# A change to a kernel

A Trainium2 kernel in raw Bass. Each change is traced through the code before it is run; then its result is given, and at the end why.

## The inputs

The reference program's inputs, by name, type and shape:

~~~text
x: float32 [8, 2048, 64]
adj: float32 [8, 2048, 2048]
nodemask: float32 [8, 2048]
L0_gnn_U: float32 [2048, 16]
L0_gnn_w_scale: float32 []
L1_gnn_W0: float32 [64, 128]
L1_gnn_b0: float32 [128]
L1_gnn_W1: float32 [128, 128]
L1_gnn_b1: float32 [128]
L1_gnn_W2: float32 [128, 128]
L1_gnn_b2: float32 [128]
L1_gnn_Wout: float32 [128, 64]
L1_gnn_bout: float32 [64]
L2_gnn_weight: float32 [64, 64]
L2_gnn_bias: float32 [64]
L3_gnn_weight: float32 [64, 64]
L3_gnn_bias: float32 [64]
L3_gnn_gamma: float32 [64]
L3_gnn_beta: float32 [64]
~~~

## The kernel

This version passes the check below. Parts that the changes do not touch are left out, as marked.

~~~python
import concourse.bass as bass
from concourse import mybir
from contextlib import ExitStack
F32 = mybir.dt.float32
F16 = mybir.dt.float16
BF16 = mybir.dt.bfloat16
ALU = mybir.AluOpType
ACT = mybir.ActivationFunctionType
AX = mybir.AxisListType
P = 128
B, N, C, H = 8, 2048, 64, 128
T = N // P
TP = T // 2
W = 512
HALF = T // 2
Q = N // W
TQ = W // P
R = 16
NC_ = T * C
LAYERS = 3
LN_EPS = 1e-5
DEG_EPS = 1e-12
BN_EPS = 1e-5
NORM_FLOOR = 1e-12
def build(nc, x_in, adj, mask_in, ut, wscale, w0, w1, w2, wout, l2w, l3w, b0, b1, b2, bout, l2b, l3b,
          gamma, beta, ident_in, fold_in, pick_in, out):
    ctx = ExitStack()
    with ctx:
        def sb(name, shape, dt=F32):
            return ctx.enter_context(nc.sbuf_tensor(name, shape, dt))
        def sem(name):
            return ctx.enter_context(nc.semaphore(name))
        def sems(name, n):
            return [sem(f"{name}{i}") for i in range(n)]
        y_all = nc.dram_tensor("y_all", (B, P, NC_), F32).ap()
        x3_all = nc.dram_tensor("x3_all", (B, P, NC_), F32).ap()
# ... lines 37 to 78 left out
        w0row = rows[:, 0, 0:H]
        tmp = rows[:, :, :].rearrange("p a w -> p (a w)")
        sq = gate[:, :, :].rearrange("p a w -> p (a w)")
        k_slot = pair[:, :, :, :].rearrange("p s h n -> p s (h n)").bitcast(F32)
        acc = ctx.enter_context(nc.psum_tensor("acc", [P, Q, W], F32))
        side = ctx.enter_context(nc.psum_tensor("side", [P, 2, 2, W], F32))
        turn, uu = side[:, :, 0, :], side[:, :, 1, :]
        u_in = sem("u_in")
        consts_in = sem("consts_in")
        const_made = sem("const_made")
        b0_in = sem("b0_in")
        u_step = sem("u_step")
        u_rounded = sem("u_rounded")
        col_in = sems("col_in", Q)
        row_in = sems("row_in", Q)
        x_in_done = sem("x_in_done")
        turned = sems("turned", Q)
        uu_done = sems("uu_done", Q)
        at_hi = sems("at_hi", Q)
        at_lo = sems("at_lo", Q)
        row_used = sems("row_used", Q)
        gated = sems("gated", Q)
        k_done = sems("k_done", Q)
        k_summed = sem("k_summed")
        k_used = sems("k_used", Q)
        row_hi = sems("row_hi", Q)
        row_lo = sems("row_lo", Q)
        deg_sum = sem("deg_sum")
        deg_done = sem("deg_done")
        d_done = sem("d_done")
        v_done = sem("v_done")
        slot_used = sems("slot_used", 2)
        at_used = sem("at_used")
        prod = sem("prod")
        evac = sem("evac")
        proj = sem("proj")
        hid_mm = sem("hid_mm")
        msg_mm = sem("msg_mm")
        msg_f = sem("msg_f")
        msg_hi = sem("msg_hi")
        msg_lo = sem("msg_lo")
        agg = sem("agg")
        relu = sem("relu")
        wd_done = sem("wd_done")
        e_scaled = sem("e_scaled")
        y_masked = sem("y_masked")
        y_summed = sem("y_summed")
        y_shift = sem("y_shift")
        y_diff = sem("y_diff")
        y_diff2 = sem("y_diff2")
        y_diff2m = sem("y_diff2m")
        y_stats = sem("y_stats")
        e_sum = sem("e_sum")
        res_step = sem("res_step")
        res_done = sem("res_done")
        cent_sum = sem("cent_sum")
        cent_mean = sem("cent_mean")
        cent_x = sem("cent_x")
        e_sq = sem("e_sq")
        e_var = sem("e_var")
        e_veps = sem("e_veps")
        e_inverse = sem("e_inverse")
        e_newton = sem("e_newton")
        e_rstd = sem("e_rstd")
        e_x = sem("e_x")
        x_hi = sem("x_hi")
        x_lo = sem("x_lo")
        y_bias = sem("y_bias")
        y_sq = sem("y_sq")
        y_var = sem("y_var")
        y_floor = sem("y_floor")
        y_rstd = sem("y_rstd")
        y_done = sem("y_done")
        y_out = sem("y_out")
        x3_out = sem("x3_out")
        fy_in = sems("fy_in", B)
        fx_in = sems("fx_in", B)
        f_dve = sem("f_dve")
        sums_ready = sem("sums_ready")
        sums_mm = sem("sums_mm")
        var_inverse = sem("var_inverse")
        var_root = sem("var_root")
        shift_ready = sem("shift_ready")
        z_scaled = sem("z_scaled")
        z_shifted = sem("z_shifted")
        z_masked = sem("z_masked")
        z_step = sem("z_step")
        z_mean = sem("z_mean")
        z_centred = sem("z_centred")
        z_sq = sem("z_sq")
        z_var = sem("z_var")
        z_inverse = sem("z_inverse")
        z_root = sem("z_root")
        z_newton = sem("z_newton")
        z_out = sem("z_out")
        f_out = sem("f_out")
        csum = part[:, 0, :]
        all_ones = w2s
        EPI = 3
        HC = HALF * C
        def half(ap, h):
            return ap[:, h * HC:(h + 1) * HC]
        def tiles(ap, h):
            return half(ap, h).rearrange("p (t c) -> p t c", c=C)
        def spread(ap, h):
            return ap[:, h * HALF:(h + 1) * HALF].unsqueeze(2).broadcast_to([P, HALF, C])
        def over_tiles(ap, n, w):
            return ap.unsqueeze(1).broadcast_to([P, n, w])
        def at_q(part_, i, q):
            return at[:, part_, bass.ds(i, 1), q * W:(q + 1) * W].rearrange("p a w -> p (a w)")
        def natural(e, h):
            bank = acc[:, h, :] if e == 3 else turn[:, h, :]
            return bank.rearrange("p (t c) -> p t c", c=C)
        def ring_block(s, q):
            return row_ring[:, q, :] if s == 0 else col_ring[:, q, :, :].rearrange("p t c -> p (t c)")
        PRODS = Q - 1 + Q
        N_CONSTS = 6 + 6 + 2 + 5 + 1 + 1
        W0_STEP = 8
        U_STEPS = W0_STEP + 3 * 4 + 3
        MEANS, INVERSE, ROOT, NEWTON = [9 * C + k * 2 * T for k in range(4)]
        OPEN = 1
        OPEN_K = 2
        def start_at_one(eng, *opened):
            for s in opened:
                eng.sem_inc(s, OPEN)
        block = ctx.enter_context(nc.Block())
        @block.sync
        def _(sp):
            def blocks(b, i, col_free, row_free):
                for q in range(Q):
                    for free, count in col_free:
                        sp.wait_ge(free[q], count)
                    sp.dma_start(col_ring[:, q, :, :],
                                 adj[bass.ds(b, 1), q * W:(q + 1) * W, bass.ds(i * P, P)]
                                 .rearrange("a (t p) c -> p (a t) c", p=P)).then_inc(col_in[q], 16)
                    for free, count in row_free:
                        sp.wait_ge(free[q], count)
                    sp.dma_start(row_ring[:, q, :], row_block(b, i, q)).then_inc(row_in[q], 16)
            def row_block(b, i, q):
                return adj[bass.ds(b, 1), bass.ds(i * P, P), q * W:(q + 1) * W].rearrange("a p c -> p (a c)")
            for dst, src in ((ident, ident_in), (fold, fold_in), (w1s, w1), (w2s, w2), (wouts, wout), (mask, mask_in)):
                sp.dma_start(dst[:, :], src).then_inc(consts_in, 16)
            for h in range(2):
                sp.dma_start(w0s[h * C:(h + 1) * C, :], w0).then_inc(consts_in, 16)
                sp.dma_start(l2ws[h * C:(h + 1) * C, :], l2w).then_inc(consts_in, 16)
                sp.dma_start(l3ws[h * C:(h + 1) * C, :], l3w).then_inc(consts_in, 16)
            for n, v in enumerate((b1, b2)):
                sp.dma_start(bias[:, n, :], v.partition_broadcast(P)).then_inc(consts_in, 16)
            for n, v in enumerate((bout, l2b, l3b, gamma, beta)):
                sp.dma_start(cbias[:, n, :], v.partition_broadcast(P)).then_inc(consts_in, 16)
            sp.dma_start(wsc[:, :], wscale.partition_broadcast(P)).then_inc(consts_in, 16)
            sp.dma_start(w0row, w0[C - 1, :].partition_broadcast(P)).then_inc(consts_in, 16)
            with sp.Fori(0, B) as b:
                last = [(row_lo, b * T + OPEN)]
                blocks(b, 0, last, last)
                sp.wait_ge(x3_out, (b + 1) * 16)
                sp.wait_ge(x_lo, b * 6 + OPEN)
                sp.dma_start(x[:, :], x_in[bass.ds(b, 1), :, :].rearrange("a p n -> p (a n)")).then_inc(x_in_done, 16)
                with sp.Fori(1, T) as i:
                    blocks(b, i, [(turned, b * T + i + OPEN)], [(row_used, b * T + i + OPEN)])
                for s in range(2):
                    for q in range(Q):
                        sp.wait_ge((row_used if s == 0 else turned)[q], (b + 1) * T + OPEN)
                        sp.dma_start(ring_block(s, q), row_block(b, s, q)).then_inc((row_in if s == 0 else col_in)[q], 16)
                with sp.Fori(1, TP) as jj:
                    for s in range(2):
                        for q in range(Q):
                            sp.wait_ge(row_lo[q], b * T + jj * 2 + s - 1 + OPEN)
                            sp.dma_start(ring_block(s, q), row_block(b, jj * 2 + s, q))\
                              .then_inc((row_in if s == 0 else col_in)[q], 16)
            yf = at[:, 0, 0:8, :].rearrange("p a n -> p (a n)").bitcast(F32)
            xf = at[:, 0, 8:16, :].rearrange("p a n -> p (a n)").bitcast(F32)
            sp.wait_ge(y_out, 16 * (B + 1))
            sp.wait_ge(x3_out, 16 * (B + 1))
            sp.wait_ge(at_used, B * T + T)
            for b in range(B):
                sp.dma_start(yf[:, b * NC_:(b + 1) * NC_], y_all[b]).then_inc(fy_in[b], 16)
            for b in range(B):
                sp.dma_start(xf[:, b * NC_:(b + 1) * NC_], x3_all[b]).then_inc(fx_in[b], 16)
            for b in range(B):
                sp.wait_ge(z_out, b + 1)
                sp.dma_start(out[b], xf[:, b * NC_:(b + 1) * NC_]).then_inc(f_out, 16)
            sp.wait_ge(f_out, 16 * B)
        @block.tensor
        def _(pe):
            def unit(b, i, q):
                n = b * T + i
                pe.wait_ge(col_in[q], (b * (T + TP) + i + 1) * 16)
                before, more = (q + 2) % Q, int(q >= 2)
                pe.wait_ge(at_lo[before], n + more + OPEN)
                for t in range(TQ):
                    mm = nc.tensor.transpose(turn[:, q % 2, t * P:(t + 1) * P], col_ring[:, q, t, :], ident[:, :])
                mm.then_inc(turned[q], 1)
                pe.wait_ge(gated[before], n + more + OPEN)
                nc.tensor.matmul(uu[:, q % 2, :], ul[:, bass.ds(i * P, P)], ur[:, q * W:(q + 1) * W],
                                 start=True, stop=True).then_inc(uu_done[q], 1)
            def k_product(n, s, q, first=False, last=False):
                pe.wait_ge(v_done, n + 1)
                mm = nc.tensor.matmul(acc[0:C, q, :], v[:, s, :], k_slot[:, s, q * W:(q + 1) * W],
                                      start=first, stop=last)
                mm.then_inc(k_used[q], 1)
            def project(e, weights, c):
                k = C if e == 0 else P
                for t in range(c * TQ, (c + 1) * TQ):
                    mm = nc.tensor.matmul(natural(e, t // HALF)[:, t % HALF, :], ht[0:k, t * P:(t + 1) * P],
                                          weights, start=True, stop=True)
                if c % 2:
                    mm.then_inc(proj, 1)
            def project_all(e, b, weights):
                for c in range(Q):
                    pe.wait_ge(evac, (b * 4 + e) * Q + (Q if e == 3 else c + 1))
                    project(e, weights, c)
            def hidden(b, c):
                pe.wait_ge(evac, (b * 4 + 1) * Q + c + 1)
                nc.tensor.matmul(uu[:, c % 2, :], w0s[:, :], ht[:, c * W:(c + 1) * W], start=True, stop=True)\
                  .then_inc(hid_mm, 1)
            def messages(b, k, c):
                pe.wait_ge(relu, (b * LAYERS + k - 1) * Q + c + 1)
                n = (b * 2 + k - 1) * Q + c
                if k > 1 or c >= 2:
                    pe.wait_ge(msg_f, n - 1)
                for t in range(TQ):
                    a = (c * TQ + t) * P
                    mm = nc.tensor.matmul(turn[:, c % 2, t * H:(t + 1) * H], ht[:, a:a + P], (w1s, w2s)[k - 1][:, :],
                                          start=True, stop=True)
                mm.then_inc(msg_mm, 1)
            def agg_step(b, k, c, j, start=False, stop=False):
                s = k - 1
                hi = pair[:, s, 0, bass.ds(j * P, P)]
                lo = pair[:, s, 1, bass.ds(j * P, P)]
                nc.tensor.matmul(acc[:, c, :], hi, at_q(0, j, c), start=start, stop=False)
                nc.tensor.matmul(acc[:, c, :], hi, at_q(1, j, c), start=False, stop=False)
                return nc.tensor.matmul(acc[:, c, :], lo, at_q(0, j, c), start=False, stop=stop)
            def aggregate(b, k, c):
                agg_step(b, k, c, 0, start=True)
                with pe.Fori(1, T - 1, 2) as j:
                    agg_step(b, k, c, j)
                    agg_step(b, k, c, j + 1)
                agg_step(b, k, c, T - 1, stop=True).then_inc(agg, 1)
            def aggregate_tiles(b, k, c, g):
                for j in range(g * TQ, (g + 1) * TQ):
                    mm = agg_step(b, k, c, j, start=(j == 0), stop=(j == T - 1))
                if g == Q - 1:
                    mm.then_inc(agg, 1)
            def first_aggregates(b, k, between):
                for g in range(2):
                    pe.wait_ge(msg_lo, (b * 2 + k - 1) * Q + g + 1)
                    aggregate_tiles(b, k, 0, g)
                    for step in between[g]:
                        step()
                for g in range(2):
                    aggregate_tiles(b, k, 1, g)
                for g in range(2, Q):
                    pe.wait_ge(msg_lo, (b * 2 + k - 1) * Q + g + 1)
                    for c in range(2):
                        aggregate_tiles(b, k, c, g)
            def x_step(i, c, h, start=False, stop=False):
                xi = xs[:, bass.ds(i, 1), :].rearrange("p a c -> p (a c)")
                return nc.tensor.matmul(acc[:, c, :], xi, at_q(h, i, c), start=start, stop=stop)
            def x_steps(c, lo, hi):
                for k in range(2):
                    x_step(lo, c + k, 0, start=(lo == 0))
                    x_step(lo, c + k, 1)
                with pe.Fori(lo + 1, min(hi, T - 1)) as i:
                    for k in range(2):
                        x_step(i, c + k, 0)
                        x_step(i, c + k, 1)
                if hi == T:
                    for k in range(2):
                        x_step(T - 1, c + k, 0)
                        x_step(T - 1, c + k, 1, stop=True).then_inc(agg, 1)
            def row_product(b, i, s, first=False, last=False):
                for q in range(Q):
                    pe.wait_ge(row_lo[q], b * T + i + 1 + OPEN)
                    for h in range(2):
                        mm = nc.tensor.matmul(acc[:, q, :], xs[:, bass.ds(i, 1), :].rearrange("p a c -> p (a c)"),
                                              pair[:, s, h, q * W:(q + 1) * W],
                                              start=(first and h == 0), stop=(last and h == 1))
                    if last and q < Q - 1:
                        mm.then_inc(prod, 1)
                mm.then_inc(slot_used[s], 1)
            def at_product(i, first=False):
                for q in range(Q):
                    x_step(i, q, 0, start=first)
                    mm = x_step(i, q, 1)
                mm.then_inc(at_used, 1)
            def at_products(lo, hi):
                with pe.Fori(lo, hi) as i:
                    at_product(i)
            def layer_3(b, more):
                pe.wait_ge(x_lo, b * 6 + 5 + OPEN)
                at_product(0, first=True)
                for k in range(2 * Q):
                    if more:
                        if k == 1:
                            pe.wait_ge(e_sum, (b + 1) * 2 * EPI)
                        unit(b + 1, k // Q, k % Q)
                    if k == 2 * Q - 1:
                        pe.wait_ge(x_lo, b * 6 + 6 + OPEN)
                    at_product(1 + k)
                at_products(2 * Q + 1, T)
                for t in range(T):
                    mm = nc.tensor.matmul(acc[:, t // TQ, t % TQ * P:(t % TQ + 1) * P], xs[:, t, :], ident16[:, :],
                                          start=False, stop=(t % TQ == TQ - 1))
                    if t % TQ == TQ - 1:
                        mm.then_inc(prod, 1)
                if more:
                    for q in range(2):
                        unit(b + 1, 2, q)
                project_all(3, b, l3ws[:, :])
                if more:
                    two_stripes(b + 1, 1, first=True)
            def two_stripes(b, jj, first=False, wait_y=True):
                n = b * T + jj * 2
# ... lines 393 to 404 left out
            def layers_0_to_2(b):
                n = b * T
                with pe.Fori(2, TP) as jj:
                    two_stripes(b, jj)
                for q in range(1, Q):
                    k_product(n + T - 2, 0, q)
                for q in range(Q):
                    k_product(n + T - 1, 1, q, last=True)
                pe.wait_ge(at_lo[3], (b + 1) * T + OPEN)
                project_all(0, b, fold[:, :])
                if type(b) is int and b == 0:
                    pe.wait_ge(u_step, U_STEPS)
                pe.wait_ge(x_lo, b * 6 + 1 + OPEN)
                pe.wait_ge(gated[3], (b + 1) * T + OPEN)
                x_steps(0, 0, HALF)
                pe.wait_ge(x_lo, b * 6 + 2 + OPEN)
                x_steps(0, HALF, T)
                x_steps(2, 0, HALF)
                hidden(b, 0)
                hidden(b, 1)
                x_steps(2, HALF, HALF + 3)
                messages(b, 1, 0)
                messages(b, 1, 1)
                x_steps(2, HALF + 3, T)
                first_aggregates(b, 1, [[lambda: hidden(b, 2), lambda: hidden(b, 3)],
                                        [lambda: messages(b, 1, 2), lambda: messages(b, 1, 3)]])
                aggregate(b, 1, 2)
                messages(b, 2, 0)
                messages(b, 2, 1)
                aggregate(b, 1, 3)
                messages(b, 2, 2)
                first_aggregates(b, 2, [[lambda: messages(b, 2, 3)], []])
                aggregate(b, 2, 2)
                pe.wait_ge(msg_f, (b + 1) * 2 * Q)
                for c in range(Q):
                    if c == 2:
                        aggregate(b, 2, 3)
                    pe.wait_ge(relu, (b * LAYERS + 2) * Q + c + 1)
                    project(1, wouts[:, :], c)
                pe.wait_ge(x_lo, b * 6 + 3 + OPEN)
                row_product(b, 0, 0, first=True)
                row_product(b, 1, 1)
                with pe.Fori(1, TP // 2) as jj:
                    row_product(b, jj * 2, 0)
                    row_product(b, jj * 2 + 1, 1)
                pe.wait_ge(x_lo, b * 6 + 4 + OPEN)
                row_product(b, HALF, 0)
                row_product(b, HALF + 1, 1)
                with pe.Fori(TP // 2 + 1, TP - 1) as jj:
                    row_product(b, jj * 2, 0)
                    row_product(b, jj * 2 + 1, 1)
                row_product(b, T - 2, 0)
                row_product(b, T - 1, 1, last=True)
                project_all(2, b, l2ws[:, :])
            start_at_one(pe, *turned, *slot_used)
            for used in k_used:
                pe.sem_inc(used, OPEN_K)
# ... lines 462 to 468 left out
            layers_0_to_2(0)
            with pe.Fori(1, B) as b:
                layer_3(b - 1, True)
                layers_0_to_2(b)
# ... lines 473 to 479 left out
        def _(act):
            def head(b, i, q):
                n = b * T + i
                act.wait_ge(turned[q], n + 1 + OPEN)
                if q == 0:
                    act.wait_ge(at_used, n + 1)
                nc.scalar.activation(at_q(0, i, q), turn[:, q % 2, :], ACT.Copy).then_inc(at_hi[q], 1)
                act.wait_ge(uu_done[q], n + 1)
                act.wait_ge(k_done[(q + 2) % Q], n + int(q >= 2) + OPEN)
                nc.scalar.activation(gate[:, q % 2, :], uu[:, q % 2, :], ACT.Sigmoid).then_inc(gated[q], 1)
            def k_sum(n, s, q):
                act.wait_ge(k_done[q], n + 1 + OPEN)
                k = k_slot[:, s, q * W:(q + 1) * W]
                nc.scalar.activation(k, k, ACT.Copy, accum_out=part[:, s, q:q + 1]).then_inc(k_summed, 1)
            def pair_of_stripes(b, jj, last):
                for s in range(2):
                    i = jj * 2 + s
                    head(b, i, 1)
                    head(b, i, 2)
                    k_sum(b * T + i, s, 0)
                    head(b, i, 3)
                    if not (last and s == 1):
                        head(b, i + 1, 0)
                    k_sum(b * T + i, s, 2)
            def squares(b, e, h):
                act.wait_ge(e_sum, b * 2 * EPI + 2 * e + h + 1)
                nc.scalar.activation(half(sq, h), half(tmp, h), ACT.Square).then_inc(e_sq, 1)
            def root(b, e, h):
                r = slice(h * HALF, (h + 1) * HALF)
                act.wait_ge(e_inverse, b * 2 * EPI + 2 * e + h + 1)
                nc.scalar.activation(rstd[:, 1, r], rstd[:, 0, r], ACT.Sqrt).then_inc(e_rstd, 1)
            def x_high(b, e, h):
                keep = C - 1 if e == 0 else C
                act.wait_ge(e_x, b * 2 * EPI + 2 * e + h + 1)
                nc.scalar.activation(xs[:, h * HALF:(h + 1) * HALF, 0:keep], tiles(x, h)[:, :, 0:keep], ACT.Copy)\
                  .then_inc(x_hi, 1)
            def norm_steps(b, e, h):
                squares(b, e, h)
                root(b, e, h)
                x_high(b, e, h)
# ... lines 520 to 533 left out
            def rectify(b, k, c):
                if k == 0:
                    act.wait_ge(hid_mm, b * Q + c + 1)
                else:
                    act.wait_ge(agg, (b * LAYERS + k) * Q + c + 1)
                nc.scalar.activation(ht[:, c * W:(c + 1) * W], uu[:, c % 2, :] if k == 0 else acc[:, c, :],
                                     ACT.Relu).then_inc(relu, 1)
            def message_high(b, k, c):
                act.wait_ge(msg_f, (b * 2 + k - 1) * Q + c + 1)
                nc.scalar.activation(pair[:, k - 1, 0, c * W:(c + 1) * W], rows[:, c % 2, :], ACT.Copy).then_inc(msg_hi, 1)
            def row_high(b, jj, s, q):
                act.wait_ge((row_in if s == 0 else col_in)[q], (b * (T + TP) + T + jj + 1) * 16)
                if q == 0:
                    act.wait_ge(agg, (b * LAYERS + 2 + s) * Q)
                    act.wait_ge(slot_used[s], b * TP + jj + OPEN)
                nc.scalar.activation(pair[:, s, 0, q * W:(q + 1) * W], ring_block(s, q), ACT.Copy).then_inc(row_hi[q], 1)
            def stats(b):
                act.wait_ge(y_diff, b + 1)
                nc.scalar.activation(sq, sq, ACT.Square).then_inc(y_diff2, 1)
            def layers_0_to_2(b, with_stats=False):
                with act.Fori(2, TP - 1) as jj:
                    pair_of_stripes(b, jj, False)
                pair_of_stripes(b, TP - 1, True)
                nc.scalar.activation(warm[:, :], ones[:, 0:1], ACT.Sqrt)
                for c in range(Q):
                    evacuate(b, 0, c)
                for h in range(2):
                    norm_steps(b, 0, h)
                for c in range(0, Q, 2):
                    evacuate(b, 1, c)
                    evacuate(b, 1, c + 1)
                    rectify(b, 0, c)
                    rectify(b, 0, c + 1)
                    message_high(b, 1, c)
                    message_high(b, 1, c + 1)
                rectify(b, 1, 0)
                rectify(b, 1, 1)
                if with_stats:
                    stats(b - 1)
                rectify(b, 1, 2)
                message_high(b, 2, 0)
                message_high(b, 2, 1)
                rectify(b, 1, 3)
                message_high(b, 2, 2)
                message_high(b, 2, 3)
                for q in range(Q):
                    row_high(b, 0, 0, q)
                rectify(b, 2, 0)
                rectify(b, 2, 1)
                norm_steps(b, 1, 0)
                rectify(b, 2, 2)
                rectify(b, 2, 3)
                for q in range(Q):
                    row_high(b, 0, 1, q)
                squares(b, 1, 1)
                row_high(b, 1, 0, 0)
                row_high(b, 1, 0, 1)
                root(b, 1, 1)
                row_high(b, 1, 0, 2)
                row_high(b, 1, 0, 3)
                row_high(b, 1, 1, 0)
                x_high(b, 1, 1)
                for q in range(1, Q):
                    row_high(b, 1, 1, q)
                with act.Fori(2, TP) as jj:
                    for s in range(2):
                        for q in range(Q):
                            row_high(b, jj, s, q)
                for c in range(Q):
                    evacuate(b, 2, c)
                for h in range(2):
                    norm_steps(b, 2, h)
                act.dma_start(x3_all[bass.ds(b, 1), :, :].rearrange("a p n -> p (a n)"), x[:, :]).then_inc(x3_out, 16)
            def layer_3(b, more):
                if more:
                    nc.scalar.activation(warm[:, :], ones[:, 0:1], ACT.Sigmoid)
                    head(b + 1, 0, 0)
                    pair_of_stripes(b + 1, 0, True)
                for c in range(Q):
                    evacuate(b, 3, c)
                if more:
                    head(b + 1, 2, 0)
                for h in range(2):
                    act.wait_ge(y_bias, b * 2 + h + 1 + OPEN)
                    nc.scalar.activation(half(tmp, h), half(y, h), ACT.Square).then_inc(y_sq, 1)
                if more:
                    pair_of_stripes(b + 1, 1, False)
                act.wait_ge(y_done, b * 2 + 2)
                act.dma_start(y_all[bass.ds(b, 1), :, :].rearrange("a p n -> p (a n)"), y[:, :]).then_inc(y_out, 16)
# ... lines 623 to 640 left out
            layers_0_to_2(0)
            with act.Fori(1, B) as b:
                layer_3(b - 1, True)
                layers_0_to_2(b, True)
# ... lines 645 to 650 left out
            def z_squares(b):
                act.wait_ge(z_centred, b + 1)
                nc.scalar.activation(sqf[:, b * NC_:(b + 1) * NC_], xf[:, b * NC_:(b + 1) * NC_], ACT.Square)\
                  .then_inc(z_sq, 1)
# ... lines 655 to 663 left out
        def _(dve):
            def unit(b, jj, s, q, first=False):
# ... lines 666 to 672 left out
                k = k_slot[:, s, q * W:(q + 1) * W]
                nc.vector.tensor_tensor(k, row_ring[:, q, :], turn[:, q % 2, :], ALU.add).then_inc(row_used[q], 1)
                nc.vector.tensor_tensor(at_q(1, i, q), turn[:, q % 2, :], at_q(0, i, q), ALU.subtract)\
                  .then_inc(at_lo[q], 1)
                if q % 2:
                    dve.wait_ge(row_used[q], n + 1 + OPEN)
                    dve.wait_ge(gated[q], n + 1 + OPEN)
                    nc.vector.scalar_tensor_tensor(k, k, 1.0, gate[:, 1, :], ALU.mult, ALU.mult,
                                                   accum_out=part[:, s, q:q + 1]).then_inc(k_done[q], 1)
            def degree(n, s):
                for q in (1, 3):
                    dve.wait_ge(k_done[q], n + 1 + OPEN)
                dve.wait_ge(k_summed, (n + 1) * 2)
                nc.vector.tensor_reduce(deg[:, s, 0:1], part[:, s, :], AX.X, ALU.add).then_inc(deg_sum, 1)
                dve.wait_ge(deg_sum, n + 1)
                nc.vector.tensor_scalar(deg[:, s, 1:2], deg[:, s, 0:1], 0.5, DEG_EPS, ALU.mult, ALU.max)\
                  .then_inc(deg_done, 1)
            u = [0]
            def u_next(ins):
                u[0] += 1
                ins.then_inc(u_step, 1)
                dve.wait_ge(u_step, u[0])
            def mean_x(b):
                dve.wait_ge(x_in_done, (b + 1) * 16)
                nc.vector.tensor_reduce(mean[:, :], x[:, :].rearrange("p (t c) -> p t c", c=C), AX.X, ALU.add)\
                  .then_inc(cent_sum, 1)
                dve.wait_ge(cent_sum, b + 1)
                nc.vector.tensor_scalar(mean[:, :], mean[:, :], -1.0 / C, None, ALU.mult).then_inc(cent_mean, 1)
                dve.wait_ge(cent_mean, b + 1)
            def norm(b, e, rows_between=False):
                nth = b * 2 * EPI + 2 * e + 1
                def scaled(h):
                    dve.wait_ge(proj, b * 8 + 2 * e + h + 1)
                    if e == 0:
                        nc.vector.tensor_tensor(tiles(tmp, h), natural(e, h), spread(wd, h), ALU.mult).then_inc(e_scaled, 1)
                    elif e == 1:
                        m = mask[:, bass.ds(b * T + h * HALF, HALF)].unsqueeze(2).broadcast_to([P, HALF, C])
                        nc.vector.tensor_tensor(tiles(tmp, h), natural(e, h), m, ALU.mult).then_inc(e_scaled, 1)
                def summed(h):
                    if e < 2:
                        dve.wait_ge(e_scaled, b * 4 + 2 * e + h + 1)
                    if e == 0:
                        dve.wait_ge(cent_x, b + 1)
                    elif h == 0:
                        dve.wait_ge(res_done, b * 2 + e)
                    nc.vector.tensor_tensor(half(tmp, h), half(tmp, h) if e < 2 else turn[:, h, :], half(x, h),
                                            ALU.add).then_inc(e_sum, 1)
                def variance(h):
                    r = rstd[:, 0, h * HALF:(h + 1) * HALF]
                    dve.wait_ge(e_sq, nth + h)
                    nc.vector.tensor_reduce(r, tiles(sq, h), AX.X, ALU.add).then_inc(e_var, 1)
                    dve.wait_ge(e_var, nth + h)
                    nc.vector.tensor_scalar(r, r, 1.0 / C, LN_EPS, ALU.mult, ALU.add).then_inc(e_veps, 1)
                    dve.wait_ge(e_veps, nth + h)
                    nc.vector.reciprocal(r, r).then_inc(e_inverse, 1)
                def deviation(h):
                    root = rstd[:, 1, h * HALF:(h + 1) * HALF]
                    other = mean[:, h * HALF:(h + 1) * HALF]
                    dve.wait_ge(e_rstd, nth + h)
                    step = 3 * (nth + h - 1)
                    nc.vector.reciprocal(other, root).then_inc(e_newton, 1)
                    dve.wait_ge(e_newton, step + 1)
                    nc.vector.tensor_tensor(other, other, rstd[:, 0, h * HALF:(h + 1) * HALF], ALU.mult).then_inc(e_newton, 1)
                    dve.wait_ge(e_newton, step + 2)
                    nc.vector.tensor_tensor(root, root, other, ALU.add).then_inc(e_newton, 1)
                def normed(h):
                    dve.wait_ge(e_newton, 3 * (nth + h))
                    nc.vector.scalar_tensor_tensor(tiles(x, h), tiles(tmp, h), 0.5, spread(rstd[:, 1, :], h), ALU.mult,
                                                   ALU.mult).then_inc(e_x, 1)
                def low(h):
                    keep = C - 1 if e == 0 else C
                    s = slice(h * HALF, (h + 1) * HALF)
                    if e == 0:
                        nc.vector.memset(xs[:, s, C - 1:C], 1.0)
                        nc.vector.memset(xs[:, s, P - 1:P], 0.0)
                    dve.wait_ge(x_hi, b * 6 + 2 * e + h + 1)
                    nc.vector.tensor_tensor(xs[:, s, C:C + keep], tiles(x, h)[:, :, 0:keep], xs[:, s, 0:keep],
                                            ALU.subtract).then_inc(x_lo, 1)
                scaled(0)
                summed(0)
                variance(0)
                deviation(0)
                normed(0)
                if e == 0:
                    scaled(1)
                low(0)
                if rows_between:
                    for q in range(Q):
                        row_low(b, 1, 1, q)
                if e > 0:
                    scaled(1)
                summed(1)
                if rows_between:
                    row_low(b, 2, 0, 0)
                    row_low(b, 2, 0, 1)
                variance(1)
                if rows_between:
                    row_low(b, 2, 0, 2)
                    row_low(b, 2, 0, 3)
                deviation(1)
                normed(1)
                if rows_between:
                    row_low(b, 3, 1, 0)
                low(1)
                if rows_between:
                    for q in range(1, Q):
                        row_low(b, 3, 1, q)
            def message(b, k, c):
                n = (b * 2 + k - 1) * Q + c
                dve.wait_ge(msg_mm, n + 1)
                nc.vector.tensor_tensor(rows[:, c % 2, :].rearrange("p (t h) -> p t h", h=H),
                                        turn[:, c % 2, :].rearrange("p (t h) -> p t h", h=H),
                                        over_tiles(bias[:, k - 1, :], TQ, H), ALU.add).then_inc(msg_f, 1)
                dve.wait_ge(msg_f, n + 1)
                dve.wait_ge(msg_hi, n + 1)
                cols = slice(c * W, (c + 1) * W)
                nc.vector.tensor_tensor(pair[:, k - 1, 1, cols], rows[:, c % 2, :], pair[:, k - 1, 0, cols],
                                        ALU.subtract).then_inc(msg_lo, 1)
            def row_low(b, i, s, q):
                dve.wait_ge(row_hi[q], b * T + i + 1)
                cols = slice(q * W, (q + 1) * W)
                nc.vector.tensor_tensor(pair[:, s, 1, cols], ring_block(s, q), pair[:, s, 0, cols], ALU.subtract)\
                  .then_inc(row_lo[q], 1)
            def stripe(b, jj, s, first=False, start=False):
                unit(b, jj, s, 0, first=first)
                if not start:
                    degree(b * T + jj * 2 + s - 1, 1 - s)
                for q in range(1, Q):
                    unit(b, jj, s, q)
            def y_sums(b):
                dve.wait_ge(y_masked, b + 1)
                sums = y_sum[:, bass.ds(b * C, C)]
                nc.vector.tensor_reduce(sums, sq.rearrange("p (t c) -> p c t", c=C), AX.X, ALU.add).then_inc(y_summed, 1)
                dve.wait_ge(y_summed, b + 1)
                nc.vector.scalar_tensor_tensor(y_mean, sums, -1.0, over[:, bass.ds(b, 1)].broadcast_to([P, C]),
                                               ALU.mult, ALU.mult).then_inc(y_shift, 1)
            def y_squares(b):
                sq_tiles = sq.rearrange("p (t c) -> p t c", c=C)
                dve.wait_ge(y_diff2, b + 1)
                nc.vector.tensor_tensor(sq_tiles, sq_tiles, mask[:, bass.ds(b * T, T)].unsqueeze(2).broadcast_to([P, T, C]),
                                        ALU.mult).then_inc(y_diff2m, 1)
                dve.wait_ge(y_diff2m, b + 1)
                nc.vector.tensor_reduce(y_sqs[:, bass.ds(b * C, C)], sq.rearrange("p (t c) -> p c t", c=C), AX.X, ALU.add)\
                  .then_inc(y_stats, 1)
            def finish_weights():
                for w in (wouts[:, :], l2ws[:, :], cbias[:, 0, :], cbias[:, 1, :]):
                    u_next(nc.vector.tensor_reduce(csum[:, 0:1], w, AX.X, ALU.add))
                    u_next(nc.vector.tensor_scalar(csum[:, 1:2], csum[:, 0:1], -1.0 / C, None, ALU.mult))
                    u_next(nc.vector.tensor_scalar(w, w, csum[:, 1:2], None, ALU.add))
                u_next(nc.vector.tensor_reduce(count[:, :], mask[:, :].rearrange("p (b t) -> p b t", t=T), AX.X, ALU.add))
                u_next(nc.vector.tensor_scalar(over[:, :], count[:, :], 1.0, None, ALU.max))
                u_next(nc.vector.reciprocal(over[:, :], over[:, :]))
                assert u[0] == U_STEPS
            def layers_0_to_2(b, with_stats=False):
                with dve.Fori(2, TP) as jj:
                    for s in range(2):
                        stripe(b, jj, s)
                degree((b + 1) * T - 1, 1)
                if type(b) is int and b == 0:
                    finish_weights()
                dve.wait_ge(v_done, (b + 1) * T)
                nc.vector.tensor_scalar(wd[:, :], d[:, :], wsc[:, :], 0.5, ALU.mult, ALU.mult).then_inc(wd_done, 1)
                dve.wait_ge(wd_done, b + 1)
                for h in range(2):
                    ins = nc.vector.tensor_tensor(tiles(x, h), tiles(x, h), spread(mean, h), ALU.add)
                ins.then_inc(cent_x, 1)
                norm(b, 0)
                for c in range(Q):
                    message(b, 1, c)
                if with_stats:
                    y_sums(b - 1)
                for c in range(Q):
                    message(b, 2, c)
                if with_stats:
                    y_squares(b - 1)
                for q in range(Q):
                    row_low(b, 0, 0, q)
                norm(b, 1, rows_between=True)
                with dve.Fori(2, TP) as jj:
                    for s in range(2):
                        for q in range(Q):
                            row_low(b, jj * 2 + s, s, q)
                norm(b, 2)
            def layer_3(b, more):
                if more:
                    for s in range(2):
                        stripe(b + 1, 0, s, first=True, start=(s == 0))
                    mean_x(b + 1)
                for h in range(2):
                    dve.wait_ge(proj, b * 8 + 6 + h + 1)
                    if h == 0:
                        dve.wait_ge(y_out, (b + 1) * 16)
                    nc.vector.tensor_tensor(tiles(y, h), natural(3, h), over_tiles(cbias[:, 2, :], HALF, C),
                                            ALU.add).then_inc(y_bias, 1)
                if more:
                    stripe(b + 1, 1, 0)
                for h in range(2):
                    r = rstd[:, 0, h * HALF:(h + 1) * HALF]
                    dve.wait_ge(y_sq, b * 2 + h + 1)
                    nc.vector.tensor_reduce(r, tiles(tmp, h), AX.X, ALU.add).then_inc(y_var, 1)
                    dve.wait_ge(y_var, b * 2 + h + 1)
                    nc.vector.tensor_scalar(r, r, NORM_FLOOR ** 2, None, ALU.max).then_inc(y_floor, 1)
                if more:
                    stripe(b + 1, 1, 1)
                for h in range(2):
                    dve.wait_ge(y_rstd, b * 2 + h + 1)
                    nc.vector.tensor_tensor(tiles(y, h), tiles(y, h), spread(rstd[:, 1, :], h), ALU.mult)\
                      .then_inc(y_done, 1)
            start_at_one(dve, *row_used, *row_lo, *at_lo, k_done[1], k_done[3], x_lo, y_bias)
            u_next(nc.vector.memset(ones[:, :], 1.0))
            u_next(nc.vector.memset(half_neg[:, :], -0.5))
            dve.wait_ge(u_in, (1 + P // R) * 16)
            h1 = xs[:, :, :].rearrange("p t c -> p (t c)").bitcast(BF16)
            u_next(nc.vector.tensor_copy(h1, ht[:, :]))
            for lr in range(2):
                u_next(nc.vector.scalar_tensor_tensor(k_slot[:, lr, :], h1, pick[:, 2 * lr:2 * lr + 1], ht[:, :],
                                                      ALU.mult, ALU.add))
            for lr, dst in ((0, ul), (1, ur)):
                dve.wait_ge(u_rounded, lr + 1)
                u_next(nc.vector.scalar_tensor_tensor(dst[:, :], rounded[lr], pick[:, 2 * lr + 1:2 * lr + 2],
                                                      k_slot[:, lr, :], ALU.mult, ALU.add))
            dve.wait_ge(consts_in, N_CONSTS * 16)
            u_next(nc.vector.tensor_tensor(w0s[:, :], w0s[:, :], w0row, ALU.subtract))
            mean_x(0)
            for jj in range(2):
                for s in range(2):
                    stripe(0, jj, s, first=(jj == 0), start=(jj + s == 0))
            layers_0_to_2(0)
            with dve.Fori(1, B) as b:
                layer_3(b - 1, True)
                layers_0_to_2(b, True)
            layer_3(B - 1, False)
            nc.vector.memset(all_ones[:, :], 1.0).then_inc(const_made, 1)
            y_sums(B - 1)
            yf = at[:, 0, 0:8, :].rearrange("p a n -> p (a n)").bitcast(F32)
            xf = at[:, 0, 8:16, :].rearrange("p a n -> p (a n)").bitcast(F32)
            sqf = at[:, 1, 0:8, :].rearrange("p a n -> p (a n)").bitcast(F32)
            work = at[:, 1, 8:10, :].rearrange("p a n -> p (a n)").bitcast(F32)
            step = [0]
            def link(ins):
                step[0] += 1
                ins.then_inc(f_dve, 1)
                dve.wait_ge(f_dve, step[0])
            def by_graph(ap):
                return ap.rearrange("p (b c) -> p b c", c=C)
            def over_channels(ap):
                return ap.unsqueeze(2).broadcast_to([P, B, C])
            means, rest, about, other = [work[:, k * B * C:(k + 1) * B * C] for k in range(4)]
            dve.wait_ge(y_summed, B)
            dve.wait_ge(at_used, B * T + T)
            link(nc.vector.tensor_reduce(ht[:, 0:C], y_sum[:, :].rearrange("p (b c) -> p c b", c=C), AX.X, ALU.add))
            nc.vector.tensor_reduce(ht[:, C:C + 1], count[:, :], AX.X, ALU.add).then_inc(sums_ready, 1)
            link(nc.vector.tensor_tensor(by_graph(means), by_graph(y_sum[:, :]), over_channels(over[:, :]), ALU.mult))
            link(nc.vector.tensor_tensor(by_graph(other), by_graph(means), over_channels(count[:, :]), ALU.mult))
            link(nc.vector.tensor_tensor(rest, y_sum[:, :], other, ALU.subtract))
            one_over, mu, var = ht[:, 8 * C:8 * C + 1], ht[:, 6 * C:7 * C], ht[:, 3 * C:4 * C]
            dve.wait_ge(sums_mm, 1)
            link(nc.vector.reciprocal(one_over, acc[:, 0, C:C + 1]))
            link(nc.vector.tensor_scalar(mu, acc[:, 0, 0:C], one_over, None, ALU.mult))
            link(nc.vector.tensor_tensor(by_graph(about), by_graph(means), over_tiles(mu, B, C), ALU.subtract))
            link(nc.vector.tensor_tensor(by_graph(other), by_graph(about), over_channels(count[:, :]), ALU.mult))
            link(nc.vector.scalar_tensor_tensor(other, rest, 2.0, other, ALU.mult, ALU.add))
            link(nc.vector.tensor_tensor(other, other, about, ALU.mult))
            y_squares(B - 1)
            dve.wait_ge(y_stats, B)
            link(nc.vector.tensor_tensor(other, other, y_sqs[:, :], ALU.add))
            nc.vector.tensor_reduce(ht[:, 2 * C:3 * C], other.rearrange("p (b c) -> p c b", c=C), AX.X, ALU.add)\
              .then_inc(sums_ready, 1)
            dve.wait_ge(sums_mm, 2)
            link(nc.vector.tensor_scalar(var, acc[:, 1, 0:C], one_over, BN_EPS, ALU.mult, ALU.add))
            nc.vector.reciprocal(var, var).then_inc(var_inverse, 1)
            root, newton = ht[:, 4 * C:5 * C], ht[:, 5 * C:6 * C]
            dve.wait_ge(var_root, 1)
            link(nc.vector.reciprocal(newton, root))
            link(nc.vector.tensor_tensor(newton, newton, var, ALU.mult))
            link(nc.vector.tensor_tensor(root, root, newton, ALU.add))
            scale, shift = ht[:, 4 * C:5 * C], ht[:, 7 * C:8 * C]
            link(nc.vector.scalar_tensor_tensor(scale, root, 0.5, cbias[:, 3, :], ALU.mult, ALU.mult))
            link(nc.vector.tensor_tensor(shift, mu, scale, ALU.mult))
            nc.vector.tensor_tensor(shift, cbias[:, 4, :], shift, ALU.subtract).then_inc(shift_ready, 1)
            def graph(ap, b):
                return ap[:, b * NC_:(b + 1) * NC_]
            def graph_tiles(ap, b):
                return graph(ap, b).rearrange("p (t c) -> p t c", c=C)
            def z_scale(b):
                dve.wait_ge(fy_in[b], 16)
                nc.vector.tensor_tensor(graph_tiles(yf, b), graph_tiles(yf, b), over_tiles(scale, T, C), ALU.mult)\
                  .then_inc(z_scaled, 1)
            def z_residual(b):
                m = ht[:, MEANS + b % 2 * T:MEANS + (b % 2 + 1) * T]
                dve.wait_ge(fx_in[b], 16)
                dve.wait_ge(z_masked, b + 1)
                nc.vector.scalar_tensor_tensor(graph(xf, b), graph(yf, b), 0.0, graph(xf, b), ALU.max, ALU.add)\
                  .then_inc(z_step, 1)
                dve.wait_ge(z_step, 2 * b + 1)
                nc.vector.tensor_reduce(m, graph_tiles(xf, b), AX.X, ALU.add).then_inc(z_step, 1)
                dve.wait_ge(z_step, 2 * b + 2)
                nc.vector.tensor_scalar(m, m, -1.0 / C, None, ALU.mult).then_inc(z_mean, 1)
            def z_deviation(b):
                r = ht[:, INVERSE + b % 2 * T:INVERSE + (b % 2 + 1) * T]
                dve.wait_ge(z_sq, b + 1)
                nc.vector.tensor_reduce(r, graph_tiles(sqf, b), AX.X, ALU.add).then_inc(z_var, 1)
                dve.wait_ge(z_var, 2 * b + 1)
                nc.vector.tensor_scalar(r, r, 1.0 / C, LN_EPS, ALU.mult, ALU.add).then_inc(z_var, 1)
                dve.wait_ge(z_var, 2 * b + 2)
                nc.vector.reciprocal(r, r).then_inc(z_inverse, 1)
            def z_finish(b):
                w = b % 2 * T
                r, root, newton = [ht[:, k + w:k + w + T] for k in (INVERSE, ROOT, NEWTON)]
                dve.wait_ge(z_root, b + 1)
                nc.vector.reciprocal(newton, root).then_inc(z_newton, 1)
                dve.wait_ge(z_newton, 3 * b + 1)
                nc.vector.tensor_tensor(newton, newton, r, ALU.mult).then_inc(z_newton, 1)
                dve.wait_ge(z_newton, 3 * b + 2)
                nc.vector.tensor_tensor(root, root, newton, ALU.add).then_inc(z_newton, 1)
                dve.wait_ge(z_newton, 3 * b + 3)
                nc.vector.scalar_tensor_tensor(graph_tiles(xf, b), graph_tiles(xf, b), 0.5,
                                               root.unsqueeze(2).broadcast_to([P, T, C]), ALU.mult, ALU.mult)\
                  .then_inc(z_out, 1)
            z_scale(0)
            z_scale(1)
            for b in range(B + 2):
                if b < B:
                    z_residual(b)
                if b + 2 < B:
                    z_scale(b + 2)
                if 1 <= b <= B:
                    z_deviation(b - 1)
                if b >= 2:
                    z_finish(b - 2)
        @block.gpsimd
        def _(pool):
            def k_even(n, s, q):
                pool.wait_ge(row_used[q], n + 1 + OPEN)
                pool.wait_ge(gated[q], n + 1 + OPEN)
                k = k_slot[:, s, q * W:(q + 1) * W]
                nc.gpsimd.tensor_tensor(k, k, gate[:, 0, :], ALU.mult).then_inc(k_done[q], 1)
            start_at_one(pool, k_done[0], k_done[2])
            pool.wait_ge(u_step, 2)
            def scaled(b, jj, s):
                n = b * T + jj * 2 + s
                di = d[:, bass.ds(jj * 2 + s, 1)]
                pool.wait_ge(deg_done, n + 1)
                nc.gpsimd.tensor_tensor(di, deg[:, s, 1:2], half_neg[:, 0:1], ALU.pow).then_inc(d_done, 1)
                pool.wait_ge(d_done, n + 1)
                pool.wait_ge(x_in_done, (b + 1) * 16)
                pool.wait_ge(k_used[3], n - 1 + OPEN_K)
                nc.gpsimd.tensor_tensor(v[:, s, :], x[:, bass.ds((jj * 2 + s) * C, C)],
                                        di.broadcast_to([P, C]), ALU.mult).then_inc(v_done, 1)
            def stripe(b, jj, s, start=False):
                n = b * T + jj * 2 + s
                k_even(n, s, 0)
                if not start:
                    scaled(b, jj - 1 + s, 1 - s)
                k_even(n, s, 2)
            def residual(b, e):
                pool.wait_ge(x_lo, b * 6 + 2 * e + OPEN)
                all_x = x[:, :].rearrange("p (t c) -> p t c", c=C)
                bias_e = over_tiles(cbias[:, e - 1, :], T, C)
                if e == 1:
                    nc.gpsimd.tensor_tensor(sq_tiles, bias_e, spread_mask(b), ALU.mult).then_inc(res_step, 1)
                    pool.wait_ge(res_step, b + 1)
                    nc.gpsimd.tensor_tensor(x[:, :], x[:, :], sq, ALU.add).then_inc(res_done, 1)
                    pool.wait_ge(res_done, b * 2 + 1)
                else:
                    nc.gpsimd.tensor_tensor(all_x, all_x, bias_e, ALU.add).then_inc(res_done, 1)
            def spread_mask(b):
                return mask[:, bass.ds(b * T, T)].unsqueeze(2).broadcast_to([P, T, C])
            sq_tiles = sq.rearrange("p (t c) -> p t c", c=C)
            y_tiles = y[:, :].rearrange("p (t c) -> p t c", c=C)
            def stats(b):
                pool.wait_ge(y_done, b * 2 + 2)
                nc.gpsimd.tensor_tensor(sq_tiles, y_tiles, spread_mask(b), ALU.mult).then_inc(y_masked, 1)
                pool.wait_ge(y_shift, b + 1)
                nc.gpsimd.tensor_tensor(sq_tiles, y_tiles, over_tiles(y_mean, T, C), ALU.add).then_inc(y_diff, 1)
            def layers_0_to_2(b, with_stats=False):
                with pool.Fori(2, TP) as jj:
                    for s in range(2):
                        stripe(b, jj, s)
                scaled(b, TP - 1, 1)
                if type(b) is int and b == 0:
                    pool.wait_ge(u_step, U_STEPS)
                residual(b, 1)
                if with_stats:
                    stats(b - 1)
                residual(b, 2)
            def layer_3(b, more):
                if more:
                    for s in range(2):
                        stripe(b + 1, 0, s, start=(s == 0))
                    stripe(b + 1, 1, 0)
                for h in range(2):
                    r = slice(h * HALF, (h + 1) * HALF)
                    pool.wait_ge(y_floor, b * 2 + h + 1)
                    nc.gpsimd.tensor_tensor(rstd[:, 1, r], rstd[:, 0, r], half_neg[:, :], ALU.pow).then_inc(y_rstd, 1)
                if more:
                    stripe(b + 1, 1, 1)
# ... lines 1070 to 1072 left out
            layers_0_to_2(0)
            with pool.Fori(1, B) as b:
                layer_3(b - 1, True)
                layers_0_to_2(b, True)
# ... lines 1077 to 1093 left out
def kernel(x, adj, nodemask, L0_gnn_U, L0_gnn_w_scale, L1_gnn_W0, L1_gnn_b0, L1_gnn_W1, L1_gnn_b1, L1_gnn_W2,
           L1_gnn_b2, L1_gnn_Wout, L1_gnn_bout, L2_gnn_weight, L2_gnn_bias, L3_gnn_weight, L3_gnn_bias,
           L3_gnn_gamma, L3_gnn_beta):
    import numpy as np
    import concourse.bacc as bacc
    from concourse.bass_utils import run_bass_kernel_spmd
    products = [(0, 0), (0, 1), (1, 0), (1, 1), (0, 2), (2, 0), (1, 2), (2, 1)]
# ... lines 1101 to 1107 left out
    def a(v):
        return np.ascontiguousarray(np.asarray(v))
# ... lines 1110 to 1122 left out
    args = {n: nc.dram_tensor(n, v.shape, mybir.dt.from_np(v.dtype), kind="ExternalInput").ap()
            for n, v in arrays.items()}
    out = nc.dram_tensor("out", (B, P, NC_), F32, kind="ExternalOutput").ap()
# ... lines 1126 to 1130 left out
~~~

## The check

Each version is built for the chip and then run in the instruction-level simulator with its race detector on. The run must end, and the outputs must be finite and agree with the reference within bounds. A version can fail by a data race, a semaphore race, a deadlock, NaN or inf, wrong values, a read of memory that it has not written, or a refusal by the build. The simulator fills memory that was never written with NaN and refuses most reads of bytes that still belong to an earlier tile.

## Change 1, to the kernel above

~~~diff
--- before.py
+++ after.py
@@ -231,10 +231,11 @@
             with sp.Fori(0, B) as b:
                 last = [(row_lo, b * T + OPEN)]
                 blocks(b, 0, last, last)
+                blocks(b, 1, [(turned, b * T + 1 + OPEN)], [(row_used, b * T + 1 + OPEN)])
                 sp.wait_ge(x3_out, (b + 1) * 16)
                 sp.wait_ge(x_lo, b * 6 + OPEN)
                 sp.dma_start(x[:, :], x_in[bass.ds(b, 1), :, :].rearrange("a p n -> p (a n)")).then_inc(x_in_done, 16)
-                with sp.Fori(1, T) as i:
+                with sp.Fori(2, T) as i:
                     blocks(b, i, [(turned, b * T + i + OPEN)], [(row_used, b * T + i + OPEN)])
                 for s in range(2):
                     for q in range(Q):
~~~

### Trace

1. The diff has one hunk, in the sync engine's loop over `b`.
   - Added: `blocks(b, 1, [(turned, b * T + 1 + OPEN)], [(row_used, b * T + 1 + OPEN)])`, placed between `blocks(b, 0, last, last)` and the `x3_out` wait. It touches `col_ring`, `row_ring`, `col_in[q]`, `row_in[q]`, and the counts of `turned[q]` and `row_used[q]`.
   - Altered: `sp.Fori(1, T)` becomes `sp.Fori(2, T)`.
   - Moved in order only: the load of `x` with its waits on `x3_out` and `x_lo` now follows stripe 1's eight loads.

2. Totals and operands. Stripes 0, 1 and 2..15 still give 16 loads per block semaphore, then the second pass gives 8, so `col_in` and `row_in` keep `T + TP` = 24 loads per batch on each q. The literal 1 for `i` gives `bass.ds(128, 128)`, formed as `blocks(b, 0, ...)` forms `bass.ds(0, 128)` from a literal. No new buffer appears. This closes on the counts.

3. Is a ring slot overwritten while still read? The column load waits for `turned[q]` at `b*T + 2`. The opening 1 plus `b*T + 1` increments reach that value, so stripe 0's transposes of that block are complete. The row load waits for `row_used[q]` at `b*T + 2`, which stripe 0's `tensor_tensor(k, row_ring[:, q, :], ...)` meets on completion. The overwrite closes on those two waits.

4. Can the added waits always be met before `x` arrives? A middle trip, b = 3, is taken first. The needed count is 3*16 + 2 = 50. On the vector queue `layer_3(2, True)` runs `stripe(b + 1, 0, s, first=True, start=(s == 0))` for both s and only then `mean_x(b + 1)`. Stripe 0 has `start=True`, so it skips `degree`. Pool's `stripe(3, 0, 0, start=True)` runs `k_even` for q 0 and 2 and skips `scaled`, so it skips the wait on `x_in_done`. The printed scalar steps `head(3, 0, q)` need `k_done` of stripe 0 only. The printed part of stripe 0 therefore needs no `x`; part of the vector `unit` is left out. The last trip, b = 7, has the same order with count 114.

5. First trip, b = 0. The sync queue issues `blocks(0, 0, ...)`: `row_lo[q] >= 1` is met by `start_at_one(dve, ..., *row_lo, ...)`. Next comes `blocks(0, 1, ...)`. At q = 0 it waits for `turned[0] >= 2`, which needs the tensor engine's stripe 0 transpose after the opening 1. If that passes, stripe 1's column load is issued and the queue reaches `row_used[0] >= 0*16 + 1 + 1 = 2`.

6. Who raises `row_used[0]` to 2? The vector engine opens it to 1 in `start_at_one(dve, *row_used, ...)`. The only printed later increment is in the vector `unit`: `nc.vector.tensor_tensor(k, row_ring[:, q, :], turn[:, q % 2, :], ALU.add).then_inc(row_used[q], 1)`. For batch 0 that `unit` is reached through `stripe(0, jj, s, ...)` in the prologue.

7. What precedes that stripe? The prologue reads `u_next(...w0s...)`, then `mean_x(0)`, then `for jj in range(2): for s in range(2): stripe(0, jj, s, ...)`. Unlike `layer_3`, the prologue puts `mean_x` ahead of both stripes. `mean_x(0)` begins with `dve.wait_ge(x_in_done, (b + 1) * 16)`, a wait for 16. The wait stands on the vector engine's own stream, and the Trainium skill gives each engine its own program counter, with cross-engine order coming only from semaphores. The stripes behind the wait cannot start.

8. Who raises `x_in_done` to 16? Only `sp.dma_start(x[:, :], x_in[...]).then_inc(x_in_done, 16)` on the sync queue, now after the `row_used[0] >= 2` wait of step 5. The Trainium skill's DMA page says a semaphore wait for a DMA happens on the issuing sequencer before dispatch, so the `x` load is never issued while that wait is unmet. The cycle is: sync waits for `row_used[0]` = 2, the vector engine stands at `x_in_done` = 16, and the load that would give 16 is behind the sync wait.

9. Could the previous order have hidden the same cycle? There the `x` load for b = 0 followed `blocks(0, 0)`, with `x_lo >= 1` opened by the vector engine before `mean_x(0)` and `x3_out >= 16` due from outside batch 0 (its opening is in omitted lines). No wait on `row_used` beyond 1 stood before it, so `mean_x(0)` could pass. The cycle is new with the moved order.

10. Weighing: steps 2 and 3 close, and the later batches show no cycle in the printed code. The batch 0 cycle does not depend on timing or data; it is met on every schedule before any output is written, and nothing unordered precedes it from this hunk. The forecast is a run that stops with the sync and vector engines waiting on each other.

Verdict before the run: it deadlocks (chance of passing: 2 in 100).

### Result

The version deadlocked.

~~~text
DeadlockException: Deadlock detected!
simulate(): machine quiescent with 18 timeline(s) still parked — deadlock:
  Core 0: DVE waits for SP, SP waits for DVE.
  The program has branches, so an instruction said to be still to come may never run.
  Core 0: DVE is stuck at I-4795 (TensorReduce, kernel.py:698): x_in_done (Sem114) is 0 and must be >= 16. SP I-190 (DMACopy, kernel.py:237) would add 16, but comes 17 instructions after I-6827, where SP is stuck.
  Core 0: SP is stuck at I-6827 (FusedRegOps, just before kernel.py:216): row_used0 (Sem131) is 1 and must be >= 2. DVE I
~~~

## Trying a fix

Steps 7 and 8 found it: DVE's `x_in_done` (0, needs 16) and SP's `row_used0` (1, needs 2); the message is cut at "DVE I". The repair moves `mean_x(0)` behind both jj = 0 stripes, matching `layer_3`; stripe 1's early loads stay.

~~~diff
--- before.py
+++ after.py
@@ -895,8 +895,9 @@
             dve.wait_ge(consts_in, N_CONSTS * 16)
             u_next(nc.vector.tensor_tensor(w0s[:, :], w0s[:, :], w0row, ALU.subtract))
-            mean_x(0)
             for jj in range(2):
                 for s in range(2):
                     stripe(0, jj, s, first=(jj == 0), start=(jj + s == 0))
+                if jj == 0:
+                    mean_x(0)
             layers_0_to_2(0)
             with dve.Fori(1, B) as b:
~~~

Stripe 0 can now raise every `row_used[q]` to 2 before the vector engine needs `x`, so the sync queue reaches the `x` load. Pool's `scaled(0, 0, 0)` waits for `x` only after stripe 0's products. Counts stay the same, and `mean` is first needed in `layers_0_to_2(0)`. The risk lies in the left-out prologues and the head of the vector `unit`; the matching order in `layer_3` makes a pass likely. Chance of passing: 90 in 100.

The patched version passed the check.

The run confirms that stripe 0 frees its ring slots without `x`; the patched version was not run on a chip. The patch cures the cycle and keeps stripe 1's early loads. It gives up having `mean_x(0)` done before the `jj == 0` stripes. The sync waits ahead of the `x` load need only stripe 0 of these, so a call right after `stripe(0, 0, 0, ...)` is another place the printed code allows; no run tested it.

## Why change 1 failed

The rule comes from the code's own waits: a load may stand behind a ring wait only if neither the work that frees the ring nor anything that this work must follow, on its own engine's stream or through a semaphore, waits for that load. Stripe 0 does not itself need `x`; it stood behind `mean_x(0)`, which does. Before the change, the batch 0 `x` load came after stripe 0's loads, whose ring waits are on `row_lo` alone. The Trainium skill has each engine run its own stream and a DMA's wait stand on the issuing sequencer, so a chip would hang too (not run).

The trace in hindsight. Steps 6 to 8 decided it. One clause of step 4 is false: of the `head(3, 0, q)` calls only q 2 and 3 wait for `k_done` of stripe 0, while q 0 and 1 wait for `k_done[2]` and `k_done[3]` at `n + OPEN`, which the last stripe of batch 2 meets. The calls also wait for `turned` and `uu_done`, and at q 0 for `at_used`. In the printed code none of these waits needs `x` of batch 3, so the step's conclusion stands. Recounted: 16 + 8 = 24 loads per semaphore and batch, 3*16 + 2 = 50, 7*16 + 2 = 114, and 2 for batch 0. Step 5 left open whether `turned[0]` passes; sync stopping at `row_used0` settles that it did. Step 4 rested partly on the left-out lines of the vector `unit`; the patched version, which passes with the same later batches, settles it. Step 9 relied on an `x3_out` opening in left-out lines, which the passing kernel must have.

To carry over. When a DMA is moved behind loads that wait for ring buffers to be freed, check, for the first loop trip as well as the later ones, whether the engine that frees those buffers waits for that DMA, directly or through another engine, before the work that frees them; the prologue may be ordered differently from the steady loop.
